# A change to a kernel

A Trainium2 kernel in raw Bass. Each change is traced through the code before it is run; then its result is given, and at the end why.

## The inputs

From the reference program:

~~~python
kernel_name = 'mk_prb_d1_jaxref_r8_05ca56'
~~~

The reference program's inputs, by name, type and shape:

~~~text
L0_attn_x: float32 [16, 256, 128]
L0_attn_conv_w: float32 [128, 1, 4]
L0_attn_conv_b: float32 [128]
L0_attn_W_r: float32 [128, 128]
L0_attn_b_r: float32 [128]
L0_attn_W_i: float32 [128, 128]
L0_attn_b_i: float32 [128]
L0_attn_log_a: float32 [128]
L0_attn_W_out: float32 [128, 128]
L0_attn_gamma: float32 [128]
L0_ffn_Wr: float32 [128, 8]
L0_ffn_W1: float32 [8, 128, 512]
L0_ffn_W2: float32 [8, 512, 128]
~~~

## The kernel

This version passes the check below. Parts that the changes do not touch are left out, as marked.

~~~python
from contextlib import ExitStack
import concourse.bass as bass
from concourse import mybir
F32 = mybir.dt.float32
I32 = mybir.dt.int32
F16 = mybir.dt.float16
F32R = mybir.dt.float32r
ALU = mybir.AluOpType
ACT = mybir.ActivationFunctionType
AX_X = mybir.AxisListType.X
P = 128
B, L, D = 16, 256, 128
T = B * L
E, F = 8, 512
CAP = T // E
C = 4
TC = T // C
SC = TC // L
# ... lines 19 to 24 stand in the diff
NS = E * ST
TAPS = 4
LN_EPS = 1e-5
RMS_EPS = 1e-6
LOGA_FLOOR = -20.0
ROUND = 1.5 * 2.0 ** 30
# ... lines 31 to 33 left out
CONV_B, BIAS_R, BIAS_I, LOG_A = (CONV_W + TAPS + i for i in range(4))
NPAR = LOG_A + 1
def rglru_moe_kernel(nc, x, params, gamma, weights, xn_rows, y_rows, out):
    x_rows = x.rearrange("b l d -> (b l) d")
    out_rows = out.rearrange("b l d -> (b l) d")
    def tile_rows(dram, t0, nt):
        return dram[t0 * P:(t0 + nt) * P, :].rearrange("(t p) d -> p t d", p=P)
    def own_rows(dram, t0, nt):
        return dram[0:T, :].rearrange("(p t) d -> p t d", t=NT)[:, t0:t0 + nt, :]
    def tiles(buf, t0, nt):
        return buf[:, t0 * D:(t0 + nt) * D].rearrange("p (t d) -> p t d", d=D)
    with ExitStack() as ctx:
        def sb(name, shape, dt=F32):
            return ctx.enter_context(nc.sbuf_tensor(name, shape, dt))
        def psum(name):
            return ctx.enter_context(nc.psum_tensor(name, [P, 512], F32))
        def sem(name):
            return ctx.enter_context(nc.semaphore(name))
        par = sb("par", [P, NPAR])
        gam = sb("gam", [P, D])
# ... lines 54 to 63 left out
        h_sb = sb("h_sb", [P, KF * CAP])
        xg_hi = sb("xg_hi", [P, CAP], F32R)
        xg_lo = sb("xg_lo", [P, CAP], F32R)
        ident = sb("ident", [P, P])
        centre = sb("centre", [P, P])
        w_router = sb("w_router", [P, P])
# ... lines 70 to 82 stand in the diff
        std = sb("std", [P, NT])
        rstd = sb("rstd", [P, NT])
        nmr = sb("nmr", [P, NT])
        half_b = sb("half_b", [P, 2])
        lna = sb("lna", [P, 8])
        top = sb("top", [P, NT])
# ... lines 89 to 103 stand in the diff
        idx_in = sb("idx_in", [P, NS], I32)
        idx_out = sb("idx_out", [P, NS], I32)
        keep = sb("keep", [P, NT])
        prob = sb("prob", [P, NT])
        sq = sb("sq", [P, D])
        ssq = sb("ssq", [P, NT])
        rms = sb("rms", [P, NT])
        values = inp[:, T // 2:T].bitcast(F16).rearrange("p (v t) -> p v t", t=NT)
        zeros = sca[:, 0:TC]
        gathered = xn_tok
        hs = xnT
        attn = sca
        ybuf = dec
        xT = dec
        bank = [psum(f"bank{i}") for i in range(8)]
        tp = [bank[0], bank[1]]
        conv_bank = [bank[2], bank[3]]
        xn_bank = [bank[4], bank[5], bank[0], bank[1]]
        centred = bank[7][:, 0:P]
        gate = [bank[4], bank[5]]
        hbank = [bank[0], bank[1], bank[2]]
        xg_bank = bank[3]
# ... lines 126 to 132 stand in the diff
            if e == E - 1 and s >= 1:
                return hbank[s - 1][:, 0:D]
            return tb[:, s * D:(s + 1) * D]
        UNITS = ((0, 4), (4, 4), (8, 8), (16, 8), (24, 8))
        NU = len(UNITS)
        x_in = [sem(f"x_in{u}") for u in range(NU)]
        par_in = sem("par_in")
        gam_in = sem("gam_in")
# ... lines 141 to 147 left out
        consts = sem("consts")
        masks = sem("masks")
        valued = sem("valued")
# ... lines 151 to 155 left out
        rstd_done = sem("rstd_done")
        nmr_done = sem("nmr_done")
        norm_act = sem("norm_act")
        norm_pool = sem("norm_pool")
        centre_done = sem("centre_done")
        centre_mm = sem("centre_mm")
# ... lines 162 to 168 stand in the diff
        route = sem("route")
        onehot_done = sem("onehot_done")
        run_done = sem("run_done")
        before_done = sem("before_done")
        shift_done = sem("shift_done")
        scaled_done = sem("scaled_done")
        exp_done = sem("exp_done")
        hi_done = sem("hi_done")
        low_done = sem("low_done")
        table_done = sem("table_done")
        dump_done = sem("dump_done")
# ... lines 180 to 208 left out
        y_done = sem("y_done")
        scattered = sem("scattered")
        y_in = [sem(f"y_in{n}") for n in range(NH)]
        weighed = sem("weighed")
        final_done = sem("final_done")
        stored = sem("stored")
# ... lines 215 to 222 stand in the diff
                count = sum(t < 4 * (n + 1) for t in mine)
# ... lines 224 to 239 stand in the diff
        ACT_AT = {0: "decay0 gates1", 1: "gates2", 2: "gates3", 3: "scale1", 7: "squares6 squares7"}
        ACT_AFTER = {0: "decay1", 1: "decay2", 2: "decay3 scale0", 3: "scale2 scale3", 4: "squares0 squares1",
                     5: "squares2 squares3", 6: "squares4 squares5"}
        DVE_AT = {0: "gated0 clip0", 1: "gated1", 2: "clip2", 3: "clip3"}
        DVE_LATE = {1: "clip1 gated2", 2: "gated3", 3: "recur0 recur1", 4: "recur2 recur3", 5: "rows0 rows1",
                    6: "rows2 rows3 rows4", 7: "rows5 rows6 rows7"}
        DVE_AFTER = {}
        def stages(plan, e, names):
            for word in plan.get(e, "").split():
                stage = word.rstrip("0123456789")
                names[stage](int(word[len(stage):]))
        @block.sync
        def _(sp):
# ... lines 253 to 264 stand in the diff
                             zeros).then_inc(zero_out, 16)
            for e in range(2, E):
                sp.wait_ge(gather_in[e - 2], 16 * ST)
                sp.dma_start(w_raw[:, e, :], weights[:, e * WW:(e + 1) * WW]).then_inc(w_in[e], 16)
            sp.wait_ge(scattered, 16 * NS)
            for n in range(NH):
                sp.dma_start(tiles(ybuf, 4 * n, 4), own_rows(y_rows, 4 * n, 4)).then_inc(y_in[n], 16)
            for n in range(0, NH, 2):
                sp.wait_ge(final_done, n + 1)
                sp.dma_start(tile_rows(out_rows, 4 * n, 4), tiles(ybuf, 4 * n, 4)).then_inc(stored, 16)
            sp.wait_ge(stored, 16 * NH)
        @block.gpsimd
        def _(pool):
            g = nc.gpsimd
            exact = dict(allow_small_or_imprecise_dtypes=True)
# ... lines 280 to 283 left out
            g.memset(ones[:, :], 1.0).then_inc(fill, 1)
            g.memset(later[:, :], 0.0).then_inc(fill, 1)
            pool.wait_ge(fill, 1)
            g.affine_select(out=ident[:, :], in_=ident[:, :], compare_op=ALU.not_equal, fill=1.0, base=0,
                            pattern=[[-1, P]], channel_multiplier=1).then_inc(ident_done, 1)
            pool.wait_ge(fill, 3)
# ... lines 290 to 296 stand in the diff
            def normalise(u):
                t0, nt = UNITS[u]
                pool.wait_ge(nmr_done, u + 1)
                for t in range(t0, t0 + nt):
                    if t in POOL_TILES:
                        g.tensor_scalar(xn_tok[:, t * D:(t + 1) * D], x_tok[:, t * D:(t + 1) * D], rstd[:, t:t + 1],
                                        nmr[:, t:t + 1], ALU.mult, ALU.add).then_inc(norm_pool, 1)
            def number(part):
                v0, v1 = part * P // 4, (part + 1) * P // 4
                g.iota(values[:, v0:v1, :], [[1, P // 4], [0, NT]], base=v0, channel_multiplier=0,
                       **exact).then_inc(valued, 1)
            for part in range(4):
                number(part)
            normalise(0)
# ... lines 311 to 323 stand in the diff
                                         ).then_inc(gather_in[e], 16)
            def scatter(e):
                for s in range(e * ST, (e + 1) * ST):
                    pool.wait_ge(y_done, s + 1 if e == E - 1 else ST * (e + 1))
                    g.indirect_dma_start(y_rows, bass.IndirectOffsetOnAxis(ap=idx_out[:, s:s + 1], axis=0),
# ... lines 329 to 335 stand in the diff
                gather(e)
            pool.wait_ge(idx_done, 2)
            pool.wait_ge(zero_out, 16 * C)
            for e in range(E):
                scatter(e)
# ... lines 341 to 343 left out
        def _(pe):
            mm = nc.tensor.matmul
            pe.wait_ge(ident_done, 1)
            for _ in range(7):
                mm(bank[7][:, 0:P], ident[:, :], ident[:, :], start=True, stop=True)
            def router(n):
                if n == 0:
                    pe.wait_ge(router_w, 1)
                transposed(pe, n)
                for t in range(4 * n, 4 * n + 4):
# ... lines 354 to 359 stand in the diff
                        pe.wait_ge(x_in[u], 16)
                if n >= 2:
                    transposed(pe, n - 2)
                for i in range(4):
                    t = 4 * n + i
                    last = nc.tensor.transpose(tp[n % 2][:, i * P:(i + 1) * P],
                                               x_tok[:, t * D:(t + 1) * D], ident[:, :])
                last.then_inc(tp_done, 1)
                if n == 0:
                    pe.wait_ge(par_in, 16)
                    pe.wait_ge(centre_done, 1)
# ... lines 371 to 376 stand in the diff
                if n >= 4:
                    pe.wait_ge(xnT_done, n - 3)
                elif n >= 2:
                    transposed(pe, NH - 4 + n)
                for i in range(4):
                    t = 4 * n + i
# ... lines 383 to 390 stand in the diff
                if first == 0:
                    pe.wait_ge(xnT_done, n + 1)
                    if n == 1:
                        pe.wait_ge(idx_done, 2)
                cols = slice(n * HT, (n + 1) * HT)
                bnk = conv_bank[n % 2][:, :]
                src = xnT[:, cols].rearrange("d (s l) -> d s l", l=L)
                dst = bnk.rearrange("d (s l) -> d s l", l=L)
                for back in range(first, last_tap):
                    if back == 0:
                        ins = mm(bnk, diag[:, TAPS - 1, :], xnT[:, cols], start=True, stop=False)
                    else:
                        ins = mm(dst[:, :, back:], diag[:, TAPS - 1 - back, :], src[:, :, 0:L - back],
                                 start=False, stop=(back == TAPS - 1))
                if last_tap == TAPS:
                    ins.then_inc(conv_mm, 1)
            def gate_half(c, i):
                n = 4 * c + i
                convolved(pe, 2 * c + i % 2)
                if n >= 2:
                    pe.wait_ge(gate_free, n - 1)
                else:
                    pe.wait_ge(xnT_done, NH)
                w = WR_T if i < 2 else WI_T
                mm(gate[n % 2][:, :], par[:, w:w + D], xc[:, c * TC + (i % 2) * HT:c * TC + (i % 2 + 1) * HT],
                   start=True, stop=True).then_inc(gate_mm, 1)
# ... lines 417 to 442 stand in the diff
                if e == 0:
                    pe.wait_ge(conv_act, PE_CONV)
                else:
                    pe.wait_ge(xg_lo_done, e)
                for i in range(ST):
                    s = e * ST + i
                    last = nc.tensor.transpose(xg_bank[:, i * P:(i + 1) * P],
                                               gathered[:, s * D:(s + 1) * D], ident[:, :])
                last.then_inc(xg_tp, 1)
            def up(e):
                pe.wait_ge(xg_lo_done, e + 1)
                pe.wait_ge(w_lo_done, e + 1)
                for k in range(KF):
# ... lines 456 to 459 left out
                    w = slice(k * P, (k + 1) * P)
                    mm(b, w_hi[:, e % 2, w], xg_hi[:, :], start=True, stop=False)
                    mm(b, w_hi[:, e % 2, w], xg_lo[:, :], start=False, stop=False)
                    mm(b, w_lo[:, e % 2, w], xg_hi[:, :], start=False, stop=True).then_inc(h_mm, 1)
            def down(e):
                if e == 0:
                    pe.wait_ge(idx_done, 2)
                else:
                    pe.wait_ge(y_done, ST * e)
                for s in range(ST):
                    for k in range(KF):
                        if s == 0:
                            pe.wait_ge(h_done, KF * e + k + 1)
                        last = mm(tile_of(e, s), h_sb[:, k * CAP + s * P:k * CAP + (s + 1) * P],
                                  w_raw[:, e, F + k * D:F + (k + 1) * D], start=(k == 0), stop=(k == KF - 1))
                    if s == ST - 1 or e == E - 1:
                        last.then_inc(y_mm, 1)
            def project(n):
# ... lines 478 to 480 left out
                else:
                    pe.wait_ge(gate_free, 4 * C)
                    pe.wait_ge(dump_done, 1)
                for i in range(4):
                    t = 4 * n + i
                    last = mm(obank[n % 3][:, i * D:(i + 1) * D], hs[:, t * P:(t + 1) * P],
# ... lines 487 to 497 stand in the diff
                    turn(e + 1)
                down(e)
                stages(PE_AT, e, names)
                if e + 1 < E:
                    up(e + 1)
                stages(PE_AFTER, e, names)
        @block.scalar
        def _(act):
            a = nc.scalar.activation
            act.dma_start(par[:, :], params).then_inc(par_in, 16)
            for u in ACT_UNITS:
                t0, nt = UNITS[u]
                act.dma_start(tiles(x_tok, t0, nt), tile_rows(x_rows, t0, nt)).then_inc(x_in[u], 16)
            nc.scalar.preload_act_table_set("sqrt_and_others")
            def root(u):
                t0, nt = UNITS[u]
                if u == 0:
                    act.wait_ge(eps_done, 3)
# ... lines 516 to 525 stand in the diff
            def untile(n):
                act.wait_ge(tp_done, n + 1)
                a(xT[:, n * HT:(n + 1) * HT], tp[n % 2][:, :], ACT.Copy).then_inc(xT_act, 1)
            def keep_columns(n):
                act.wait_ge(xn_tp, n + 1)
                a(xnT[:, n * HT:(n + 1) * HT], xn_bank[n % 4][:, :], ACT.Copy).then_inc(xnT_done, 1)
# ... lines 532 to 549 stand in the diff
                act.wait_ge(w_in[e], 16)
                if e >= 2:
                    act.wait_ge(h_mm, KF * (e - 1))
                a(w_hi[:, e % 2, :], w_raw[:, e, 0:F], ACT.Copy).then_inc(w_hi_done, 1)
            nc.scalar.preload_act_table_set("natural_log_exp_and_others")
# ... lines 555 to 559 left out
            a(shifted[:, :, :], shifted[:, :, :], ACT.Exp).then_inc(exp_done, 1)
            def biased(n):
                act.wait_ge(conv_mm, n + 1)
                a(xc[:, n * HT:(n + 1) * HT], conv_bank[n % 2][:, :], ACT.Identity,
                  bias=par[:, CONV_B:CONV_B + 1]).then_inc(conv_act, 1)
            def gate_half(c, i):
                n = 4 * c + i
# ... lines 567 to 573 stand in the diff
            def gates(c):
                for i in range(4):
                    gate_half(c, i)
            def decay(c):
                cols = slice(c * TC, (c + 1) * TC)
# ... lines 579 to 585 left out
            def columns(e):
                act.wait_ge(xg_tp, e + 1)
                a(xg_hi[:, :], xg_bank[:, :], ACT.Copy).then_inc(xg_done, 1)
# ... lines 589 to 593 left out
            def scale(c):
                cols = slice(c * TC, (c + 1) * TC)
# ... lines 596 to 605 left out
                act.wait_ge(ssq_done, 4 * (n + 1))
                a(rms[:, 4 * n:4 * n + 4], ssq[:, 4 * n:4 * n + 4], ACT.Sqrt, bias=eps[:, 1:2],
                  scale=1.0 / D).then_inc(rms_std, 1)
            act.wait_ge(coef, 5)
            a(lna[:, 4:5], lna[:, 3:4], ACT.Ln).then_inc(lna_act, 1)
# ... lines 611 to 622 stand in the diff
                if e + 1 < E:
                    columns(e + 1)
                stages(ACT_AT, e, names)
                if e + 1 < E:
                    relu(e + 1)
# ... lines 628 to 648 left out
        def _(dve):
            v = nc.vector
            v.memset(emask[:, :, :], 1.0).then_inc(masks, 1)
            v.memset(tmask[:, :, :], 1.0).then_inc(masks, 1)
            v.memset(offset[:, :], -(P / 2 + 0.5) / P).then_inc(masks, 1)
            v.memset(zeros, 0.0).then_inc(zeroed, 1)
            dve.wait_ge(masks, 2)
            v.memset(emask[:, :, 0:1], 0.0).then_inc(masks, 1)
            v.memset(tmask[:, :, 0:1], 0.0).then_inc(masks, 1)
            dve.wait_ge(ident_done, 1)
            v.tensor_scalar(centre[:, :], ident[:, :], -1.0 / D, None, ALU.add).then_inc(centre_done, 1)
            log_a = par[:, LOG_A:LOG_A + 1]
            def moments(u):
                t0, nt = UNITS[u]
                dve.wait_ge(x_in[u], 16)
                for t in range(t0, t0 + nt, 2):
                    v.bn_stats(stats[:, t:t + 2, :].rearrange("p t c -> p (t c)"),
                               x_tok[:, t * D:(t + 2) * D].rearrange("p (j d) -> p d j", j=2)
                               ).then_inc(stat_done, 1)
            def inverse(u):
                t0, nt = UNITS[u]
                cols = slice(t0, t0 + nt)
                dve.wait_ge(std_done, u + 1)
                v.reciprocal(rstd[:, cols], std[:, cols]).then_inc(rstd_done, 1)
# ... lines 673 to 681 stand in the diff
            inverse(0)
            v.tensor_scalar(lna[:, 0:1], log_a, LOGA_FLOOR, None, ALU.max).then_inc(coef, 1)
            v.tensor_scalar(lna[:, 6:7], log_a, -LOGA_FLOOR, 0.0, ALU.add, ALU.min).then_inc(coef, 1)
# ... lines 685 to 699 stand in the diff
                ins.then_inc(route, 1)
# ... lines 701 to 747 stand in the diff
            v.tensor_scalar(dump[:, :, :], dump[:, :, :], float(T // 2), None, ALU.add).then_inc(dump_done, 1)
            dve.wait_ge(dump_done, 1)
            dve.wait_ge(table_done, 1)
# ... lines 751 to 759 stand in the diff
            dve.wait_ge(coef, 4)
            v.reciprocal(lna[:, 3:4], lna[:, 2:3]).then_inc(coef, 1)
            def weights_rest(e):
                dve.wait_ge(w_hi_done, e + 1)
                v.tensor_tensor(w_lo[:, e % 2, :], w_raw[:, e, 0:F], w_hi[:, e % 2, :].bitcast(F32),
                                ALU.subtract).then_inc(w_lo_done, 1)
            weights_rest(0)
            kept = put(v.tensor_scalar(keep[:, :], hi16[:, :], float(CAP), None, ALU.is_lt))
            dve.wait_ge(exp_done, 1)
            need(put(v.tensor_reduce(top[:, :], shifted[:, :, :], AX_X, ALU.add)))
            need(put(v.reciprocal(prob[:, :], top[:, :])))
            need(kept)
            v.tensor_tensor(prob[:, :], prob[:, :], keep[:, :], ALU.mult).then_inc(prob_done, 1)
            dve.wait_ge(lna_act, 2)
            v.tensor_scalar(lna[:, 5:6], lna[:, 4:5], lna[:, 6:7], 4.0, ALU.add, ALU.mult).then_inc(coef, 1)
            taps = [0]
            def convolve(first, last):
                cols = slice(first * HT, last * HT)
                src = xnT[:, cols].rearrange("d (s l) -> d s l", l=L)
                dst = xc[:, cols].rearrange("d (s l) -> d s l", l=L)
                for back in range(TAPS):
                    k = CONV_W + TAPS - 1 - back
                    if back == 0:
                        ins = v.tensor_scalar(xc[:, cols], xnT[:, cols], par[:, k:k + 1],
                                              par[:, CONV_B:CONV_B + 1], ALU.mult, ALU.add)
                    else:
                        dve.wait_ge(conv_dve, taps[0])
                        ins = v.scalar_tensor_tensor(dst[:, :, back:], src[:, :, 0:L - back], par[:, k:k + 1],
                                                     dst[:, :, back:], ALU.mult, ALU.add)
                    ins.then_inc(conv_dve, 1)
                    taps[0] += 1
            def columns_rest(e):
                dve.wait_ge(xg_done, e + 1)
                v.tensor_tensor(xg_lo[:, :], xg_bank[:, :], xg_hi[:, :].bitcast(F32),
                                ALU.subtract).then_inc(xg_lo_done, 1)
            def clip(c):
                cols = slice(c * TC, (c + 1) * TC)
                dve.wait_ge(square_done, c + 1)
                v.tensor_scalar(sca[:, cols], sca[:, cols], 1.0, -0.25, ALU.min, ALU.mult).then_inc(clip_done, 1)
            def halves(c):
                return [slice(n * HT, (n + 1) * HT) for n in (2 * c, 2 * c + 1)]
            def gated(c):
# ... lines 802 to 804 left out
                for half in halves(c):
                    last = v.scalar_tensor_tensor(inp[:, half], inp[:, half], 1.0, xc[:, half], ALU.add, ALU.mult)
                last.then_inc(gated_done, 1)
            def recur(c):
                dve.wait_ge(scale_done, c + 1)
                dve.wait_ge(gated_done, c + 1)
                for half in halves(c):
                    v.tensor_tensor(inp[:, half], inp[:, half], sca[:, half], ALU.mult).then_inc(input_done, 1)
                for s in range(SC):
                    o = c * TC + s * L
                    dve.wait_ge(input_done, 2 * c + 1 + s // 2)
                    last = v.tensor_tensor_scan(hs[:, o:o + L], dec[:, o:o + L], inp[:, o:o + L], 0.0,
                                                ALU.mult, ALU.add)
                last.then_inc(scan_done, 1)
            def evict(e):
                if e < E - 1:
                    dve.wait_ge(y_mm, e + 1)
                    v.tensor_copy(gathered[:, e * ST * D:(e + 1) * ST * D], tb[:, :]).then_inc(y_done, ST)
                    return
                for s in range(ST):
                    dve.wait_ge(y_mm, e + 1 + s)
                    t = e * ST + s
                    v.tensor_copy(gathered[:, t * D:(t + 1) * D], tile_of(e, s)).then_inc(y_done, 1)
            def rows(n):
                dve.wait_ge(rms_std, n + 1)
                if n == 0:
                    dve.wait_ge(gam_in, 16)
                v.reciprocal(rms[:, 4 * n:4 * n + 4], rms[:, 4 * n:4 * n + 4]).then_inc(rms_done, 1)
                dve.wait_ge(rms_done, n + 1)
                for i in range(4):
                    t = 4 * n + i
                    v.scalar_tensor_tensor(attn[:, t * D:(t + 1) * D], obank[n % 3][:, i * D:(i + 1) * D],
                                           rms[:, t:t + 1], gam[:, :], ALU.mult, ALU.mult).then_inc(attn_done, 1)
                dve.wait_ge(attn_done, 4 * (n + 1))
                cols = slice(4 * n * D, 4 * (n + 1) * D)
                v.tensor_tensor(x_tok[:, cols], x_tok[:, cols], attn[:, cols], ALU.add).then_inc(sum_done, 1)
# ... lines 841 to 850 stand in the diff
                if e + 1 < E:
                    columns_rest(e + 1)
                stages(DVE_AT, e, names)
                evict(e)
                stages(DVE_LATE, e, names)
# ... lines 856 to 859 left out
            for n in range(NH):
                dve.wait_ge(y_in[n], 16)
                dve.wait_ge(sum_done, n + 1)
                if n % 2 == 0:
                    for t in range(4 * n, 4 * n + 4):
                        cols = slice(t * D, (t + 1) * D)
                        last = v.scalar_tensor_tensor(ybuf[:, cols], ybuf[:, cols], prob[:, t:t + 1], x_tok[:, cols],
                                                      ALU.mult, ALU.add)
                else:
                    cols = slice(n * HT, (n + 1) * HT)
                    dve.wait_ge(weighed, 4 * (n // 2 + 1))
                    last = v.tensor_tensor(ybuf[:, cols], ybuf[:, cols], x_tok[:, cols], ALU.add)
                last.then_inc(final_done, 1)
def kernel(**inputs):
# ... lines 874 to 877 left out
    params = _np.concatenate([
        a["ffn_Wr"], a["attn_W_r"].T, a["attn_W_i"].T, a["attn_W_out"].T,
        a["attn_conv_w"].reshape(D, TAPS), a["attn_conv_b"].reshape(D, 1), a["attn_b_r"].reshape(D, 1),
# ... lines 881 to 898 left out
~~~

## The check

Each version is built for the chip and then run in the instruction-level simulator with its race detector on. The run must end, and the outputs must be finite and agree with the reference within bounds. A version can fail by a data race, a semaphore race, a deadlock, NaN or inf, wrong values, a read of memory that it has not written, or a refusal by the build. The simulator fills memory that was never written with NaN and refuses most reads of bytes that still belong to an earlier tile. The race detector takes semaphore waits and drains, with what follows from them, as order. Queue order serves between TensorE's matmuls and transposes, except in the row-tile case below; on another engine it does not order a compute instruction's write after an earlier compute instruction's read, whatever the distance. It also counts as data races, when nothing orders them, two engines on one PSUM bank and 32-partition quadrant, reads included; two matmuls from different row tiles of one tiling mode into one bank and quadrant; and two Pool instructions in which different Q7 cores both read or both write the same 16 partitions, the cores being counted from each operand's start partition. A wait on an engine's compute instruction covers its earlier compute instructions. Most reads of SBUF or PSUM bytes last written under another tensor's name are refused, padding included.

## Change 1, to the kernel above

~~~diff
--- before.py
+++ after.py
@@ -19,6 +19,8 @@
 NH = 8
 HT = T // NH
 NT = T // P
+NP = 2
+PT = NT // NP
 KF = F // P
 WW = F + KF * D
 ST = CAP // P
@@ -70,13 +72,13 @@
         diag = sb("diag", [P, TAPS, P])
         ones = sb("ones", [P, P], F16)
         later = sb("later", [P, P], F16)
-        offset = sb("offset", [P, E * NT], F16)
+        offset = sb("offset", [P, E * PT], F16)
         tok_id = sb("tok_id", [P, NT], F16)
-        block_id = sb("block_id", [P, ST, NT], F16)
+        block_id = sb("block_id", [P, ST, PT], F16)
         slot_in = sb("slot_in", [P, ST])
         spare = sb("spare", [P, E, ST])
         emask = sb("emask", [P, NT, E])
-        tmask = sb("tmask", [P, E, NT])
+        tmask = sb("tmask", [P, E, PT])
         eps = sb("eps", [P, 3])
         quarter = eps[:, 2:3]
         stats = sb("stats", [P, NT, 3])
@@ -89,15 +91,15 @@
         eq = sb("eq", [P, NT, E])
         nth = sb("nth", [P, NT, E])
         shifted = sb("shifted", [P, NT, E])
-        onehot = sb("onehot", [P, E, NT], F16)
-        numbered = sb("numbered", [P, E, NT], F16)
-        run = sb("run", [P, E, NT], F16)
-        picked = sb("picked", [P, E, NT])
+        onehot = sb("onehot", [P, NP, E, PT], F16)
+        numbered = sb("numbered", [P, NP, E, PT], F16)
+        run = sb("run", [P, NP, E, PT], F16)
+        picked = sb("picked", [P, NP, E, PT])
         rank = sb("rank", [P, NT])
         hi16 = sb("hi16", [P, NT], F16)
         lo16 = sb("lo16", [P, NT], F16)
-        in_block = sb("in_block", [P, ST, NT], F16)
-        hi_val = sb("hi_val", [P, E, ST, NT], F16)
+        in_block = sb("in_block", [P, NP, ST, PT], F16)
+        hi_val = sb("hi_val", [P, NP, E, ST, PT], F16)
         low_eq = sb("low_eq", [P, P, NT], F16)
         empty = sb("empty", [P, E, ST])
         dump = sb("dump", [P, E, ST])
@@ -126,7 +128,7 @@
         tb = bank[6]
         logits = bank[6][:, 0:NT * E]
         table = bank[3][:, 0:NS]
-        before = bank[7][:, 0:E * NT]
+        before = [bank[7][:, h * E * PT:(h + 1) * E * PT] for h in range(NP)]
         totals = bank[7][:, E * NT:E * NT + E]
         obank = [bank[4], bank[5], bank[7]]
         def tile_of(e, s):
@@ -162,7 +164,6 @@
         router_w = sem("router_w")
         tp_done = sem("tp_done")
         xT_act = sem("xT_act")
-        xT_dve = sem("xT_dve")
         xn_tp = sem("xn_tp")
         xnT_done = sem("xnT_done")
         logits_done = sem("logits_done")
@@ -215,8 +216,8 @@
         block = ctx.enter_context(nc.Block())
         POOL_TILES = (2, 3, 6, 7, 10, 11, 14, 15, 18, 19, 22, 23, 26, 27, 30, 31)
         ACT_TILES = (0, 1, 4, 5, 8, 9, 12, 13, 16, 17, 20, 21, 24, 25, 28, 29)
-        DVE_HALVES = (3, 5, 7)
         ACT_UNITS = (1, 3)
+        COUNT_AT = 6
         PE_CONV = 2
         def normalised(eng, n):
             for done, mine in ((norm_act, ACT_TILES), (norm_pool, POOL_TILES)):
@@ -224,16 +225,13 @@
                 if count:
                     eng.wait_ge(done, count)
         def transposed(eng, n):
-            if n in DVE_HALVES:
-                eng.wait_ge(xT_dve, sum(m <= n for m in DVE_HALVES))
-            else:
-                eng.wait_ge(xT_act, n + 1 - sum(m <= n for m in DVE_HALVES))
+            eng.wait_ge(xT_act, n + 1)
         def convolved(eng, n):
             if n < PE_CONV:
                 eng.wait_ge(conv_act, n + 1)
             else:
                 eng.wait_ge(conv_dve, TAPS * (n // 2))
-        LOW_STARTS = (0, 10, 20, 28)
+        LOW_STARTS = (0, 8, 16, 22, 28)
         PE_AT = {0: "gates1", 1: "gates2", 2: "gates3", 4: "project0", 5: "project2", 6: "project4",
                  7: "project6 project7"}
         PE_AFTER = {4: "project1", 5: "project3", 6: "project5"}
@@ -253,12 +251,18 @@
             for u, (t0, nt) in enumerate(UNITS):
                 if u not in ACT_UNITS:
                     sp.dma_start(tiles(x_tok, t0, nt), tile_rows(x_rows, t0, nt)).then_inc(x_in[u], 16)
-            for e in range(2):
+            for u in ACT_UNITS:
+                sp.wait_ge(x_in[u], 16)
+            sp.wait_ge(x_in[NU - 1], 16)
+            def first_weights(e):
                 sp.dma_start(w_raw[:, e, :], weights[:, e * WW:(e + 1) * WW]).then_inc(w_in[e], 16)
-            sp.dma_start(gam[:, :], gamma.partition_broadcast(P)).then_inc(gam_in, 16)
+            first_weights(0)
             for u, (t0, nt) in enumerate(UNITS):
                 normalised(sp, (t0 + nt) // 4 - 1)
                 sp.dma_start(own_rows(xn_rows, t0, nt), tiles(xn_tok, t0, nt)).then_inc(xn_out, 16)
+                if u == 2:
+                    first_weights(1)
+            sp.dma_start(gam[:, :], gamma.partition_broadcast(P)).then_inc(gam_in, 16)
             sp.wait_ge(zeroed, 1)
             for c in range(C):
                 sp.dma_start(y_rows[c * TC:(c + 1) * TC, :].rearrange("(p j) d -> p (j d)", p=P),
@@ -290,7 +294,7 @@
             g.affine_select(out=later[:, :], in_=later[:, :], compare_op=ALU.is_ge, fill=-1.0, base=0,
                             pattern=[[1, P]], channel_multiplier=-1).then_inc(consts, 1)
             g.iota(tok_id[:, :], [[1, NT]], base=-T // 2, channel_multiplier=NT, **exact).then_inc(consts, 1)
-            g.iota(block_id[:, :, :], [[P, ST], [0, NT]], base=0, channel_multiplier=0, **exact).then_inc(consts, 1)
+            g.iota(block_id[:, :, :], [[P, ST], [0, PT]], base=0, channel_multiplier=0, **exact).then_inc(consts, 1)
             g.iota(slot_in[:, :], [[P, ST]], base=0, channel_multiplier=1, **exact).then_inc(consts, 1)
             g.iota(spare[:, :, :], [[CAP, E], [P, ST]], base=T // 2, channel_multiplier=1,
                    **exact).then_inc(consts, 1)
@@ -311,13 +315,14 @@
             normalise(1)
             normalise(2)
             normalise(3)
+            normalise(4)
             pool.wait_ge(par_in, 16)
             pool.wait_ge(ident_done, 1)
             for k in range(TAPS):
                 g.tensor_scalar(diag[:, k, :], ident[:, :], par[:, CONV_W + k:CONV_W + k + 1], 0.0, ALU.mult,
                                 ALU.add).then_inc(diag_done, 1)
-            normalise(4)
             def gather(e):
+                pool.wait_ge(xn_tp, e + 1)
                 for s in range(e * ST, (e + 1) * ST):
                     g.indirect_dma_start(gathered[:, s * D:(s + 1) * D], None, xn_rows,
                                          bass.IndirectOffsetOnAxis(ap=idx_in[:, s:s + 1], axis=0)
@@ -329,7 +334,6 @@
                                          gathered[:, s * D:(s + 1) * D], None,
                                          bounds_check=T - 1, oob_is_err=False).then_inc(scattered, 16)
             pool.wait_ge(xn_out, 16 * NU)
-            pool.wait_ge(xn_tp, NH)
             pool.wait_ge(idx_done, 1)
             AHEAD = 4
             for e in range(AHEAD):
@@ -354,6 +358,28 @@
                     last = mm(bank[6][:, t * E:t * E + D], xT[:, t * P:(t + 1) * P], w_router[:, :],
                               start=True, stop=True)
                 last.then_inc(logits_done, 1)
+            def counts(h):
+                if h == 0:
+                    pe.wait_ge(masks, 3)
+                    pe.wait_ge(consts, 5)
+                mm(before[h], ones[:, :], offset[:, :], start=True, stop=False)
+                for earlier in range(h):
+                    mm(before[h], ones[:, :], run[:, earlier, :, PT - 1:PT].to_broadcast([P, E, PT]),
+                       start=False, stop=False)
+                pe.wait_ge(onehot_done, h + 1)
+                mm(before[h], later[:, :], onehot[:, h, :, :].rearrange("p e t -> p (e t)"), start=False, stop=False)
+                pe.wait_ge(run_done, h + 1)
+                mm(before[h], ones[:, :], run[:, h, :, :].rearrange("p e t -> p (e t)"), start=False,
+                   stop=True).then_inc(before_done, 1)
+            def table_of(h):
+                pe.wait_ge(hi_done, h + 1)
+                for t in range(h * PT, (h + 1) * PT):
+                    if t in LOW_STARTS:
+                        pe.wait_ge(low_done, LOW_STARTS.index(t) + 1)
+                    last = mm(table, low_eq[:, :, t], hi_val[:, h, :, :, t - h * PT].rearrange("p e s -> p (e s)"),
+                              start=(t == 0), stop=(t == NT - 1))
+                if h == NP - 1:
+                    last.then_inc(table_done, 1)
             for n in range(NH):
                 for u, (t0, nt) in enumerate(UNITS):
                     if t0 == 4 * n:
@@ -371,6 +397,8 @@
                     mm(centred, centre[:, :], par[:, ROUTER:ROUTER + D], start=True, stop=True).then_inc(centre_mm, 1)
                 if n >= 1:
                     router(n - 1)
+                if n == COUNT_AT:
+                    counts(0)
             router(NH - 1)
             def columns_of(n):
                 normalised(pe, n)
@@ -383,8 +411,6 @@
                     last = nc.tensor.transpose(xn_bank[n % 4][:, i * P:(i + 1) * P],
                                                xn_tok[:, t * D:(t + 1) * D], ident[:, :])
                 last.then_inc(xn_tp, 1)
-            for n in range(4):
-                columns_of(n)
             def conv(n, first, last_tap):
                 if n == 0 and first == 0:
                     pe.wait_ge(diag_done, TAPS)
@@ -417,26 +443,19 @@
             def gates(c):
                 for i in range(4):
                     gate_half(c, i)
-            pe.wait_ge(masks, 3)
-            pe.wait_ge(consts, 5)
-            mm(before, ones[:, :], offset[:, :], start=True, stop=False)
-            pe.wait_ge(onehot_done, 1)
-            mm(before, later[:, :], onehot[:, :, :].rearrange("p e t -> p (e t)"), start=False, stop=False)
-            pe.wait_ge(run_done, 1)
-            mm(before, ones[:, :], run[:, :, :].rearrange("p e t -> p (e t)"), start=False,
-               stop=True).then_inc(before_done, 1)
-            mm(totals, ones[:, :], run[:, :, NT - 1], start=True, stop=True).then_inc(before_done, 1)
-            for n in range(4, NH):
+            columns_of(0)
+            columns_of(1)
+            table_of(0)
+            counts(1)
+            for h in range(NP):
+                last = mm(totals, ones[:, :], run[:, h, :, PT - 1], start=(h == 0), stop=(h == NP - 1))
+            last.then_inc(before_done, 1)
+            for n in range(2, 6):
                 columns_of(n)
-            conv(0, 0, 2)
-            pe.wait_ge(hi_done, 1)
-            for t in range(NT):
-                if t in LOW_STARTS:
-                    pe.wait_ge(low_done, LOW_STARTS.index(t) + 1)
-                last = mm(table, low_eq[:, :, t], hi_val[:, :, :, t].rearrange("p e s -> p (e s)"),
-                          start=(t == 0), stop=(t == NT - 1))
-            last.then_inc(table_done, 1)
-            conv(0, 2, TAPS)
+            table_of(1)
+            columns_of(6)
+            columns_of(7)
+            conv(0, 0, TAPS)
             conv(1, 0, TAPS)
             def turn(e):
                 pe.wait_ge(gather_in[e], 16 * ST)
@@ -487,11 +506,11 @@
                               par[:, WO_T:WO_T + D], start=True, stop=True)
                 last.then_inc(o_mm, 1)
             names = {"gates": gates, "project": project}
+            gate_half(0, 0)
             turn(0)
-            gate_half(0, 0)
             gate_half(0, 1)
+            gate_half(0, 2)
             up(0)
-            gate_half(0, 2)
             gate_half(0, 3)
             for e in range(E):
                 if e + 1 < E:
@@ -516,10 +535,9 @@
                 act.wait_ge(stat_done, (t0 + nt) // 2)
                 a(std[:, t0:t0 + nt], stats[:, t0:t0 + nt, 2], ACT.Sqrt, bias=eps[:, 0:1],
                   scale=1.0 / D).then_inc(std_done, 1)
-            def normalise(u):
-                t0, nt = UNITS[u]
-                act.wait_ge(nmr_done, u + 1)
-                for t in range(t0, t0 + nt):
+            def normalise(n):
+                act.wait_ge(nmr_done, 1 + next(u for u, (t0, nt) in enumerate(UNITS) if 4 * n < t0 + nt))
+                for t in range(4 * n, 4 * n + 4):
                     if t in ACT_TILES:
                         a(xn_tok[:, t * D:(t + 1) * D], x_tok[:, t * D:(t + 1) * D], ACT.Identity,
                           scale=rstd[:, t:t + 1], bias=nmr[:, t:t + 1]).then_inc(norm_act, 1)
@@ -532,18 +550,24 @@
             root(0)
             untile(0)
             untile(1)
+            normalise(0)
             root(1)
-            normalise(0)
             untile(2)
+            normalise(1)
             root(2)
-            normalise(1)
+            untile(3)
+            normalise(2)
             untile(4)
+            normalise(3)
             root(3)
-            normalise(2)
+            untile(5)
+            normalise(4)
             untile(6)
+            normalise(5)
             root(4)
-            normalise(3)
-            normalise(4)
+            untile(7)
+            normalise(6)
+            normalise(7)
             for n in range(NH):
                 keep_columns(n)
             def lead(e):
@@ -567,7 +591,7 @@
                 dst, bias = (dec, 0) if i < 2 else (inp, 1)
                 act.wait_ge(gate_mm, n + 1)
                 if c == 2 and i == 2:
-                    act.wait_ge(low_done, 4)
+                    act.wait_ge(low_done, len(LOW_STARTS))
                 o = c * TC + (i % 2) * HT
                 a(dst[:, o:o + HT], gate[n % 2][:, :], ACT.Tanh, bias=half_b[:, bias:bias + 1],
                   scale=0.5).then_inc(gate_free, 1)
@@ -611,12 +635,12 @@
             nc.scalar.preload_act_table_set("exp_and_others")
             biased(0)
             biased(1)
-            columns(0)
             act.wait_ge(coef, 4)
             gate_half(0, 0)
+            columns(0)
             gate_half(0, 1)
+            gate_half(0, 2)
             relu(0)
-            gate_half(0, 2)
             gate_half(0, 3)
             names = {"gates": gates, "decay": decay, "scale": scale, "squares": squares}
             for e in range(E):
@@ -673,9 +697,6 @@
                 dve.wait_ge(rstd_done, u + 1)
                 v.scalar_tensor_tensor(nmr[:, cols], stats[:, cols, 1], -1.0, rstd[:, cols], ALU.mult,
                                        ALU.mult).then_inc(nmr_done, 1)
-            def untile(n):
-                dve.wait_ge(tp_done, n + 1)
-                v.tensor_copy(xT[:, n * HT:(n + 1) * HT], tp[n % 2][:, :]).then_inc(xT_dve, 1)
             moments(0)
             dve.wait_ge(centre_mm, 1)
             v.tensor_copy(w_router[:, :], centred).then_inc(router_w, 1)
@@ -685,15 +706,6 @@
             v.tensor_scalar(half_b[:, :], par[:, BIAS_R:BIAS_I + 1], 0.5, None, ALU.mult).then_inc(coef, 1)
             moments(1)
             inverse(1)
-            moments(2)
-            untile(3)
-            inverse(2)
-            moments(3)
-            untile(5)
-            inverse(3)
-            moments(4)
-            untile(7)
-            inverse(4)
             results = [0]
             def put(ins):
                 results[0] += 1
@@ -701,47 +713,69 @@
                 return results[0]
             def need(n):
                 dve.wait_ge(route, n)
-            def per_token(ap):
-                return ap.unsqueeze(2).to_broadcast([P, NT, E])
+            def per_token(ap, n):
+                return ap.unsqueeze(2).to_broadcast([P, n, E])
             lg = logits.rearrange("p (t e) -> p t e", e=E)
-            dve.wait_ge(logits_done, NH)
-            need(put(v.tensor_reduce(top[:, :], lg, AX_X, ALU.max)))
-            need(put(v.tensor_tensor(eq[:, :, :], lg, per_token(top[:, :]), ALU.is_equal)))
-            dve.wait_ge(masks, 5)
-            need(put(v.tensor_tensor_scan(nth[:, :, :].rearrange("p t e -> p (t e)"),
-                                          emask[:, :, :].rearrange("p t e -> p (t e)"),
-                                          eq[:, :, :].rearrange("p t e -> p (t e)"), 0.0, ALU.mult, ALU.add)))
-            v.scalar_tensor_tensor(onehot[:, :, :], nth[:, :, :].rearrange("p t e -> p e t"), 1.0,
-                                   eq[:, :, :].rearrange("p t e -> p e t"), ALU.is_equal,
-                                   ALU.mult).then_inc(onehot_done, 1)
-            dve.wait_ge(onehot_done, 1)
-            v.tensor_tensor_scan(run[:, :, :].rearrange("p e t -> p (e t)"),
-                                 tmask[:, :, :].rearrange("p e t -> p (e t)"),
-                                 onehot[:, :, :].rearrange("p e t -> p (e t)"), 0.0, ALU.mult,
-                                 ALU.add).then_inc(run_done, 1)
-            dve.wait_ge(consts, 5)
-            number = put(v.tensor_tensor(numbered[:, :, :], onehot[:, :, :],
-                                         tok_id[:, :].unsqueeze(1).to_broadcast([P, E, NT]), ALU.mult))
-            dve.wait_ge(before_done, 2)
-            need(put(v.tensor_tensor(picked[:, :, :].rearrange("p e t -> p (e t)"), before,
-                                     onehot[:, :, :].rearrange("p e t -> p (e t)"), ALU.mult)))
-            need(put(v.tensor_reduce(rank[:, :], picked[:, :, :].rearrange("p e t -> p t e"), AX_X, ALU.add)))
-            need(put(v.tensor_scalar(hi16[:, :], rank[:, :], ROUND, -ROUND, ALU.add, ALU.add)))
-            low = put(v.scalar_tensor_tensor(lo16[:, :], rank[:, :], P / 2 - 0.5, hi16[:, :], ALU.add, ALU.subtract))
+            number = [0] * NP
+            def marks(h):
+                t = slice(h * PT, (h + 1) * PT)
+                dve.wait_ge(logits_done, (h + 1) * PT // 4)
+                need(put(v.tensor_reduce(top[:, t], lg[:, t, :], AX_X, ALU.max)))
+                need(put(v.tensor_tensor(eq[:, t, :], lg[:, t, :], per_token(top[:, t], PT), ALU.is_equal)))
+                if h == 0:
+                    dve.wait_ge(masks, 5)
+                need(put(v.tensor_tensor_scan(nth[:, t, :].rearrange("p t e -> p (t e)"),
+                                              emask[:, t, :].rearrange("p t e -> p (t e)"),
+                                              eq[:, t, :].rearrange("p t e -> p (t e)"), 0.0, ALU.mult, ALU.add)))
+                v.scalar_tensor_tensor(onehot[:, h, :, :], nth[:, t, :].rearrange("p t e -> p e t"), 1.0,
+                                       eq[:, t, :].rearrange("p t e -> p e t"), ALU.is_equal,
+                                       ALU.mult).then_inc(onehot_done, 1)
+                dve.wait_ge(onehot_done, h + 1)
+                v.tensor_tensor_scan(run[:, h, :, :].rearrange("p e t -> p (e t)"),
+                                     tmask[:, :, :].rearrange("p e t -> p (e t)"),
+                                     onehot[:, h, :, :].rearrange("p e t -> p (e t)"), 0.0, ALU.mult,
+                                     ALU.add).then_inc(run_done, 1)
+                if h == 0:
+                    dve.wait_ge(consts, 5)
+                number[h] = put(v.tensor_tensor(numbered[:, h, :, :], onehot[:, h, :, :],
+                                                tok_id[:, t].unsqueeze(1).to_broadcast([P, E, PT]), ALU.mult))
             def over(ap, n):
-                return ap.unsqueeze(1).to_broadcast([P, n, NT])
-            need(put(v.tensor_tensor(in_block[:, :, :], block_id[:, :, :], over(hi16[:, :], ST), ALU.is_equal)))
-            need(number)
-            v.tensor_tensor(hi_val[:, :, :, :], numbered[:, :, :].unsqueeze(2).to_broadcast([P, E, ST, NT]),
-                            in_block[:, :, :].unsqueeze(1).to_broadcast([P, E, ST, NT]), ALU.mult
-                            ).then_inc(hi_done, 1)
-            dve.wait_ge(valued, 4)
-            need(low)
-            for t0, t1 in zip(LOW_STARTS, LOW_STARTS[1:] + (NT,)):
-                t = slice(t0, t1)
-                v.tensor_tensor(low_eq[:, :, t], values[:, :, t],
-                                lo16[:, t].unsqueeze(1).to_broadcast([P, P, t1 - t0]),
-                                ALU.is_equal).then_inc(low_done, 1)
+                return ap.unsqueeze(1).to_broadcast([P, n, PT])
+            def places(h):
+                t = slice(h * PT, (h + 1) * PT)
+                dve.wait_ge(before_done, h + 1)
+                need(put(v.tensor_tensor(picked[:, h, :, :].rearrange("p e t -> p (e t)"), before[h],
+                                         onehot[:, h, :, :].rearrange("p e t -> p (e t)"), ALU.mult)))
+                need(put(v.tensor_reduce(rank[:, t], picked[:, h, :, :].rearrange("p e t -> p t e"), AX_X, ALU.add)))
+                need(put(v.tensor_scalar(hi16[:, t], rank[:, t], ROUND, -ROUND, ALU.add, ALU.add)))
+                low = put(v.scalar_tensor_tensor(lo16[:, t], rank[:, t], P / 2 - 0.5, hi16[:, t], ALU.add,
+                                                 ALU.subtract))
+                need(put(v.tensor_tensor(in_block[:, h, :, :], block_id[:, :, :], over(hi16[:, t], ST),
+                                         ALU.is_equal)))
+                need(number[h])
+                v.tensor_tensor(hi_val[:, h, :, :, :],
+                                numbered[:, h, :, :].unsqueeze(2).to_broadcast([P, E, ST, PT]),
+                                in_block[:, h, :, :].unsqueeze(1).to_broadcast([P, E, ST, PT]), ALU.mult
+                                ).then_inc(hi_done, 1)
+                if h == 0:
+                    dve.wait_ge(valued, 4)
+                need(low)
+                for t0, t1 in zip(LOW_STARTS, LOW_STARTS[1:] + (NT,)):
+                    if h * PT <= t0 < (h + 1) * PT:
+                        v.tensor_tensor(low_eq[:, :, t0:t1], values[:, :, t0:t1],
+                                        lo16[:, t0:t1].unsqueeze(1).to_broadcast([P, P, t1 - t0]),
+                                        ALU.is_equal).then_inc(low_done, 1)
+            moments(2)
+            inverse(2)
+            moments(3)
+            inverse(3)
+            marks(0)
+            moments(4)
+            inverse(4)
+            places(0)
+            marks(1)
+            places(1)
+            dve.wait_ge(before_done, NP + 1)
             need(put(v.tensor_tensor(empty[:, :, :], slot_in[:, :].unsqueeze(1).to_broadcast([P, E, ST]),
                                      totals.unsqueeze(2).to_broadcast([P, E, ST]), ALU.is_ge)))
             need(put(v.tensor_tensor(dump[:, :, :], empty[:, :, :], spare[:, :, :], ALU.mult)))
@@ -751,9 +785,9 @@
             v.tensor_scalar(idx_in[:, :], table, float(T // 2), None, ALU.add).then_inc(idx_done, 1)
             v.tensor_tensor(idx_out[:, :], table, dump[:, :, :].rearrange("p e s -> p (e s)"),
                             ALU.add).then_inc(idx_done, 1)
-            v.tensor_tensor(shifted[:, :, :], lg, per_token(top[:, :]), ALU.subtract).then_inc(shift_done, 1)
+            v.tensor_tensor(shifted[:, :, :], lg, per_token(top[:, :], NT), ALU.subtract).then_inc(shift_done, 1)
             dve.wait_ge(shift_done, 1)
-            v.tensor_tensor(shifted[:, :, :], shifted[:, :, :], per_token(rstd[:, :]),
+            v.tensor_tensor(shifted[:, :, :], shifted[:, :, :], per_token(rstd[:, :], NT),
                             ALU.mult).then_inc(scaled_done, 1)
             dve.wait_ge(lna_act, 1)
             v.tensor_scalar(lna[:, 2:3], lna[:, 1:2], 1.0, None, ALU.add).then_inc(coef, 1)
@@ -841,10 +875,11 @@
             def taps_of_chunk(c):
                 convolve(2 * c, 2 * c + 2)
             names = {"gated": gated, "clip": clip, "recur": recur, "rows": rows}
-            dve.wait_ge(xnT_done, NH)
+            dve.wait_ge(xnT_done, 4)
             taps_of_chunk(1)
             weights_rest(1)
             columns_rest(0)
+            dve.wait_ge(xnT_done, NH)
             taps_of_chunk(2)
             taps_of_chunk(3)
             for e in range(E):
~~~

### Trace

1. Hunks in order.
 - NP=2 and PT=16 added; offset, block_id and tmask shrink to PT, while onehot, numbered, run, picked, in_block and hi_val gain an NP axis.
 - `before` becomes two slices of bank 7: columns 0:128 and 128:256. totals stays at 256:264.
 - xT_dve and DVE_HALVES go; every untile is on ACT; `transposed` waits `xT_act, n + 1`.
 - LOW_STARTS becomes (0, 8, 16, 22, 28).
 - SP waits for x loads, then reorders the weight, xn_rows and gamma DMAs.
 - Pool: block_id iota over PT; normalise(4) before diag; gather(e) waits `xn_tp, e + 1`, not NH.
 - PE: counts(h) and table_of(h) added, with counts(0) inside the n loop at n=6; columns_of and conv order changes.
 - ACT: normalise per group of four tiles; low_done count; columns(0) and gate_half order.
 - DVE: marks(h) and places(h) replace the routing block; wait on before_done 3 for totals; xnT_done wait split 4/8.

2. Sizes. E*PT = 8*16 = 128, so before[0] and before[1] are 512 bytes each and totals starts at byte 1024 of the 2 KiB bank. The per-partition totals of onehot, run, picked and hi_val are unchanged, since NP*PT = NT; offset, block_id and tmask shrink. No space question arises.

3. Can counts(0) at n=6 deadlock? It waits `onehot_done, 1`, which marks(0) gives after `logits_done, 4` (router(3), run at n=4) and after inverse(3). inverse(3) needs std_done 4, from ACT root(3), which stands after untile(4) (tp_done 5, PE n=4) and normalise(3) (group 3 is tiles 12..15, unit 2, nmr_done 3, given by inverse(2)). root(3) needs stat_done 12, and moments(3) is the 12th. All of it precedes counts(0) without needing it. moments(4) comes after marks(0), and root(4) needs untile(6), that is tp_done 7, which is given before counts(0). before_done 1 then frees places(0). No cycle.

4. Does table_of see its inputs? table_of(0) waits hi_done 1, then low_done 1 at t=0 and 2 at t=8; places(0) gives pieces 0:8 and 8:16. table_of(1) waits 3, 4 and 5 at 16, 22 and 28; places(1) gives three pieces. Counts agree. The table group in bank 3 stays open across other matmuls, but those go to banks 4, 5, 0, 1 and 7, and conv(1), the next user of bank 3, waits idx_done 2. Closed.

5. Does gather(e) overwrite xn_tok too soon? It writes tiles 4e..4e+3. columns_of(e) reads the same four tiles, and xn_tp reaches e+1 after it; the xn_out wait covers the DRAM copy. columns_of(6) and (7) follow table_of(1) on PE with no wait on a gather. Closed.

6. conv reads: taps_of_chunk(1) covers halves 2 and 3, and xnT_done 4 means halves 0..3 are written. Chunks 2 and 3 keep the wait for 8. Closed.

7. Bank 7, first crossing: counts(1) opens before[1] with start=True. Can DVE still be reading before[0]? On PE, table_of(0) precedes it and waits hi_done 1, and hi_val in places(0) follows `need(put(...picked...))`, so that read is finished. Clearing the bank's bits is harmless, because before[0]'s group had closed. This crossing is ordered.

8. Bank 7, second crossing: after counts(1) has incremented before_done to 2, PE issues `mm(totals, ones[:, :], run[:, h, :, PT - 1], ...)` twice, the last raising it to 3. DVE's places(1) does `dve.wait_ge(before_done, h + 1)`, which is 2, and reads `before[h]` at columns 128:256 of bank 7. Does anything hold the totals matmuls until that read ends, or the read until the totals end? PE has no wait between the two; DVE waits for 3 only after places(1). The old code waited `before_done, 2`, which covered totals as well. The PE write and the VectorE read share bank 7 and all four quadrants, unordered. The Trainium skill's PSUM page states that a TensorE write and a VectorE read in one bank and quadrant collide even at disjoint columns.

9. Bank 6, same question. logits = bank[6][:, 0:256]. The old block waited `logits_done, NH` before touching lg. Now marks(0) waits `(h + 1) * PT // 4` = 4 and reads `lg[:, t, :]` for tiles 0..15, columns 0:128, in the max reduce and in is_equal. PE meanwhile issues router(4) at n=5, writing bank 6 from column 128 (t=16) on, and router(5) at n=6 from column 160, before counts(0).
 Does a wait separate them? router(n) waits `transposed(pe, n)`, an ACT semaphore: xT_act 5 for n=4, 6 for n=5. ACT untile(5) waits only tp_done 6 and its queue; normalise(3) before it needs nmr_done 3, that is inverse(2), which precedes marks(0). Nothing on that path follows marks(0)'s reads. In the other direction, marks(0) depends on root(3), after untile(4), but untile(4) only enables router(4); it does not complete it. The first PE wait tied to marks(0) is onehot_done 1 in counts(0), after router(5). Columns are disjoint, so values survive in order, but bank and quadrants are shared: a second unordered pair.

10. marks(1) waits logits_done 8, so its own reads of bank 6 are clean, and the later `shifted` read follows it. The centred read in bank 7 is closed by router_w before router(0), which precedes counts(0).

11. Semaphore counts: before_done, hi_done, low_done and xT_act each have one producing engine and increments in queue order, so no ambiguous waits appear. New operands are strided SBUF reads by TensorE (`run[..., PT-1]`, broadcast) and fp16 on VectorE; no illegality shows.

12. Weighing: bytes and counts agree, and there is no deadlock. Two PSUM bank sharings have no ordering wait: bank 6 between router(4)/router(5) and marks(0), reached first, and bank 7 between totals and places(1). Both lack an ordering edge on every schedule, and the check names bank sharing a data race. The forecast is a report of a data race, most likely on bank 6.

Verdict before the run: it fails with a data race (chance of passing: 4 in 100).

### Result

The version failed with a data race.

~~~text
PsumBankConflict: PSUM bank conflict (core 0): DVE READ(bank6) and the earlier PE WRITE(bank6) both use PSUM bank 6, partitions 0-31, and nothing orders them: the earlier instruction is PE instruction #52 and engine DVE is only synchronized with PE instructions through #44.
Prior Instruction I-468 :  PE Matmult out=[dt.float32@bank6_set+152:[[512, 128], [1, 128]]] in=[dt.float32@w_router_set:[[128, 128], [1, 128]], dt.float32@dec_set+2432:[[4096, 128], [1, 128]]] start_tensor_calc=True stop_tensor_calc=True tile_size=(128, 128) tile_position=(0, 0)  update:S[logits_done]++1
Current Instruction I-1483 : DVE TensorReduce wait:S[logits_done]>=4 out=[dt.float32@top_set:[[32, 128], [1, 16]]] in=[dt.float32@bank6_set:[[512, 128], [8, 16], [1, 8]]] op=AluOpType.max axis=AxisListType.X  update:S[route]++1
~~~

## Trying a fix

Step 9 found it. Column 152 is tile 19, so PE #52 ends `router(4)`; the DVE `TensorReduce`, waiting `logits_done>=4`, is synchronized only through PE #44. `router(4)` must wait for `onehot_done`. Step 8's bank 7 pair is mended too: `places(1)` waits for the totals.

~~~diff
--- before.py
+++ after.py
@@ -354,4 +354,6 @@
                 if n == 0:
                     pe.wait_ge(router_w, 1)
+                if n == PT // 4:
+                    pe.wait_ge(onehot_done, 1)
                 transposed(pe, n)
                 for t in range(4 * n, 4 * n + 4):
@@ -744,5 +746,5 @@
             def places(h):
                 t = slice(h * PT, (h + 1) * PT)
-                dve.wait_ge(before_done, h + 1)
+                dve.wait_ge(before_done, h + 1 if h < NP - 1 else NP + 1)
                 need(put(v.tensor_tensor(picked[:, h, :, :].rearrange("p e t -> p (e t)"), before[h],
                                          onehot[:, h, :, :].rearrange("p e t -> p (e t)"), ALU.mult)))
~~~

`onehot_done` 1 follows both logit reads of `marks(0)`, whose inputs come from `router(3)` and from `root(3)`, which stands before `untile(5)`; the new PE wait closes no cycle. The totals follow `counts(1)` with no further wait, so count 3 is reachable. No space changes. The remaining risk is a fault beyond the first stop, such as the broadcast matmul in `counts(1)` or an omitted line. A pass is likely. Chance of passing: 85 in 100.

The patched version passed the check.

The pass confirms that the two waits, together, leave no conflict and no deadlock; neither hunk was tested alone, and the patched version was not run on a chip. One reason in the try was inexact: `marks(0)` takes no input from `root(3)`. It only stands on DVE after `inverse(3)`, which waits for `root(3)`, and the conclusion that no cycle closes is unchanged. The patch cures the fault by order. It gives up the overlap of `router(4)` with `marks(0)`, up to the onehot rather than only the two logit reads, and that of `totals` with the `picked` read. Routing in two parts stays.

## Why change 1 failed

The deciding rule is the checker's PSUM bank rule: two engines on one bank and quadrant need an ordering wait, reads included. The Trainium skill's PSUM page backs it for the chip: such a meeting raises `PSUM_COLLISION`, at disjoint columns too, and the reader mostly gets wrong data. A chip run is harmed whenever the two overlap in time (not run). Before the change, `dve.wait_ge(logits_done, NH)` and `dve.wait_ge(before_done, 2)` protected banks 6 and 7.

The trace in hindsight. Steps 8 and 9 decided it, and both hold: step 9 named the pair that the message shows, and step 8 the one in bank 7.

The result settles that bank 6 is reported first, as step 12 ranked it. The failing run stopped before the bank 7 pair, so no run shows that fault by itself. It rests on the code, as step 8 reads it.

To carry over. When a wait for all of a producer's matmuls is split so that a reader starts after the first part, check that the later PSUM writes go to another bank or another quadrant, or that a wait orders them and the reader, whichever comes first; disjoint columns of one bank are not enough.
